# A change to a kernel

A Trainium2 kernel in raw Bass. Each change is traced through the code before it is run; then its result is given, and at the end why.

## The inputs

From the reference program:

~~~python
kernel_name = 'mk_gnn_resnorm_d1_gnn_r64_184bc8'
_drawn_inputs = setup_inputs
def setup_inputs(seed: int=0):
    np.random.seed(seed)
    _w = jnp.asarray
    def _rec_inputs():
        import jax
        import jax.numpy as jnp
        _gk = jax.random.key(seed)
        x = -0.0003713 + 1 * jax.random.normal(jax.random.fold_in(_gk, 1), (50000, 256), jnp.float32)
        src = jax.random.randint(jax.random.fold_in(_gk, 2), (25000,), 0, 50000, jnp.int32)
        dst = jnp.minimum((50000 * jax.random.uniform(jax.random.fold_in(_gk, 3), (25000,)) ** 2.0).astype(jnp.int32), 49999)
        _o = jnp.argsort(dst, stable=True)
        src = src[_o]
        dst = dst[_o]
        return (x, src, dst)
    x, src, dst = _rec_inputs()
    def _L0_gnn_setup():
        import jax, jax.numpy as jnp
        import numpy as np
        N = 50000
        E = 500000
        D = 256
        key = jax.random.key(seed)
        ks = jax.random.split(key, 12)
        s = 0.02
        x = jax.random.normal(ks[0], (N, D), dtype=jnp.float32)
        edge_index = jax.random.randint(ks[1], (2, E), 0, N, dtype=jnp.int64)
        W1 = jax.random.normal(ks[2], (D, 2 * D), dtype=jnp.float32) * s
        b1 = jax.random.normal(ks[3], (D,), dtype=jnp.float32) * s
        W2 = jax.random.normal(ks[4], (D, D), dtype=jnp.float32) * s
        b2 = jax.random.normal(ks[5], (D,), dtype=jnp.float32) * s
        w_ih = jax.random.normal(ks[6], (3 * D, D), dtype=jnp.float32) * s
        w_hh = jax.random.normal(ks[7], (3 * D, D), dtype=jnp.float32) * s
        b_ih = jax.random.normal(ks[8], (3 * D,), dtype=jnp.float32) * s
        b_hh = jax.random.normal(ks[9], (3 * D,), dtype=jnp.float32) * s
        gamma = jnp.ones((D,), dtype=jnp.float32)
        beta = jnp.zeros((D,), dtype=jnp.float32)
        return {'x': x, 'edge_index': edge_index, 'W1': W1, 'b1': b1, 'W2': W2, 'b2': b2, 'w_ih': w_ih, 'w_hh': w_hh, 'b_ih': b_ih, 'b_hh': b_hh, 'gamma': gamma, 'beta': beta}
    _L0_gnn_all = _L0_gnn_setup()
    _L0_gnn_in = {k: v for k, v in _L0_gnn_all.items() if k in ('W1', 'b1', 'W2', 'b2', 'w_ih', 'w_hh', 'b_ih', 'b_hh', 'gamma', 'beta')}
    del _L0_gnn_all
    return {'x': x, 'src': src, 'dst': dst, 'L0_gnn_W1': _L0_gnn_in['W1'], 'L0_gnn_b1': _L0_gnn_in['b1'], 'L0_gnn_W2': _L0_gnn_in['W2'], 'L0_gnn_b2': _L0_gnn_in['b2'], 'L0_gnn_w_ih': _L0_gnn_in['w_ih'], 'L0_gnn_w_hh': _L0_gnn_in['w_hh'], 'L0_gnn_b_ih': _L0_gnn_in['b_ih'], 'L0_gnn_b_hh': _L0_gnn_in['b_hh'], 'L0_gnn_gamma': _L0_gnn_in['gamma'], 'L0_gnn_beta': _L0_gnn_in['beta']}
def setup_inputs(seed=0):
    import zlib
    import numpy as np
    out = dict(_drawn_inputs(seed))
    spreads = {'L0_gnn_gamma': (1.0, 0.2), 'L0_gnn_beta': (0.0, 0.1)}
    factors = {'L0_gnn_W1': 7.12,
     'L0_gnn_b1': 8.0,
     'L0_gnn_W2': 6.92,
     'L0_gnn_b2': 8.0,
     'L0_gnn_w_ih': 6.696,
     'L0_gnn_b_ih': 5.35,
     'L0_gnn_b_hh': 8.0}
    for name, (base, spread) in spreads.items():
        noise = np.random.default_rng([zlib.crc32(name.encode()), seed]).standard_normal(out[name].shape)
        drawn = base * np.exp(spread * noise) if base else spread * noise
        out[name] = jnp.asarray(drawn.astype(out[name].dtype))
    for name, factor in factors.items():
        out[name] = (out[name] * factor).astype(out[name].dtype)
    return out
~~~

## The kernel

This version passes the check below. Parts that the changes do not touch are left out, as marked.

~~~python
from contextlib import ExitStack
import numpy as np
import concourse.bass as bass
from concourse import mybir
P = 128
D = 256
KC = D // P
G3 = 3 * D
NODES = 50000
EDGES = 25000
BLOCKS = 392
PAIRS = BLOCKS // 2
NODES_PAD = BLOCKS * P
TILES = 196
EDGES_PAD = TILES * P
QUAD = 4
SPAN = QUAD * P
LAG = 2 * QUAD
QU = 4
UNROLL = 2 * QU
# ... lines 21 to 29 stand in the diff
EMPTY = float(1 << 20)
T_LOW = 8
CODE_EXP = 127 + 10 - 24
EPS_LN = 1e-5
EPS_CNT = 1e-8
C_IDENT, C_FROM, C_IOTA = 0, P, 2 * P
C_BLOCK = 3 * P
C_CODE = C_BLOCK + BLOCKS
C_PART = C_CODE + TILES
C_ROW = C_PART + 1
C_SLOT = C_ROW + TILES
C_ALL = C_SLOT + P
# ... lines 42 to 54 left out
def gnn_layer(nc, x, xt, src, dst, w1t, b1, w2, b2, wiht, whht, bih, bhh, gamma, beta, consts, out):
    f32, f32r, i32 = mybir.dt.float32, mybir.dt.float32r, mybir.dt.int32
    fp16 = mybir.dt.float16
    ACT, ALU = mybir.ActivationFunctionType, mybir.AluOpType
    ctx = ExitStack()
    with ctx:
        def sb(name, shape, dt=f32, until=ctx):
            return until.enter_context(nc.sbuf_tensor(name, shape, dt))
        def sem(name):
            return ctx.enter_context(nc.semaphore(name))
        def sems(name, n):
            return [sem(f"{name}{i}") for i in range(n)]
        messages = nc.dram_tensor("messages", [EDGES_PAD, ROW], f32, kind="Internal").ap()
# ... lines 68 to 71 left out
        cst = sb("cst", [P, C_ALL])
        ident = cst[:, C_IDENT:C_IDENT + P]
        from_here, every, iota = (sb(n, [P, P], fp16) for n in ("from_here", "every", "iota"))
        slots = sb("slots", [P, P], fp16)
        blocks = sb("blocks", [P, BLOCKS], fp16)
        iota1 = sb("iota1", [P, P])
        srci, dsti = sb("srci", [P, TILES], i32), sb("dsti", [P, TILES], i32)
        blkf, locf, ranks = (sb(n, [P, TILES]) for n in ("blkf", "locf", "ranks"))
        slot_row = sb("slot_row", [P, BLOCKS], i32)
        slot_used = sb("slot_used", [P, BLOCKS])
        rcount = sb("rcount", [P, BLOCKS])
        whh = sb("whh", [P, KC, G3])
        wxh, wxl = sb("wxh", [P, KC, G3], f32r), sb("wxl", [P, KC, G3], f32r)
        bias_hn = sb("bias_hn", [P, D], f32r)
        bias_rows = sb("bias_rows", [P, ROW], f32r)
        ones = sb("ones", [P, P], f32r)
        gammab, betab = sb("gammab", [P, D]), sb("betab", [P, 2 * D])
# ... lines 89 to 94 stand in the diff
        before, put = sb("before", [P, ROW], f32r, until=early), sb("put", [P, ROW], f32r, until=early)
        total = sb("total", [P, 2, G3], until=early)
        bias_c, bias_gate = sb("bias_c", [P, G3], until=early), sb("bias_gate", [P, G3], until=early)
# ... lines 98 to 107 stand in the diff
        src_now, dst_now = sb("src_now", [P, 2, XE], i32, until=early), sb("dst_now", [P, 2, XE], i32, until=early)
        ohb, oha = sb("ohb", [P, 2, BLOCKS], fp16, until=early), sb("oha", [P, 1, P], fp16, until=early)
        ohl = sb("ohl", [P, 2, P], fp16, until=early)
        up_to_tile, later = sb("up_to_tile", [P, 2], until=early), sb("later", [P, 2], until=early)
# ... lines 112 to 119 stand in the diff
        w2s, b2s = sb("w2s", [P, KC, D], until=setup), sb("b2s", [P, KC], until=setup)
        b2b = sb("b2b", [P, KC, P], until=setup)
        wih = sb("wih", [P, KC, G3], until=setup)
        parity, place, pairi, loci = (sb(n, [P, TILES], i32, until=setup) for n in ("parity", "place", "pairi", "loci"))
        blkt = sb("blkt", [P, 2, P], fp16, until=setup)
        pairf, parityf = sb("pairf", [P, TILES], until=setup), sb("parityf", [P, TILES], until=setup)
        setup.close()
        msg = sb("msg", [P, EU, ROW], f32r, until=early)
        early.close()
        xs, xts = sb("xs", [P, QU, 2 * D]), sb("xts", [P, QU, 2 * D])
# ... lines 130 to 136 stand in the diff
        xh, xl = sb("xh", [P, QU, D], f32r), sb("xl", [P, QU, D], f32r)
        st1, ag1 = sb("st1", [P, QU, 2, 6]), sb("ag1", [P, QU, 2, 2])
        usum, nm2, sq2 = (sb(n, [P, QU, 2]) for n in ("usum", "nm2", "sq2"))
        ve1, ve2, rs1, rs2, nmr = (sb(n, [P, QU, 2]) for n in ("ve1", "ve2", "rs1", "rs2", "nmr"))
        uu, yy = sb("uu", [P, QU, 2 * D]), sb("yy", [P, QU, 2 * D])
        pn = [ctx.enter_context(nc.psum_tensor(f"banks{i}", [P, 2, 2, 512], f32)) for i in range(2)]
        pe_t, p_cum = pn[0][:, 0, 0, :], pn[0][:, 0, 1, :]
        p_tab, p_cnt = pn[0][:, 1, 0, :], pn[0][:, 1, 1, :]
        p_hid, p_g = pn[1][:, 0, :, :], pn[1][:, 1, :, :]
        ld_e, ld_c, ld_w1, ld_w = sem("ld_e"), sem("ld_c"), sem("ld_w1"), sem("ld_w")
        idx_ready, w1_hi, w1_ready = sem("idx_ready"), sem("w1_hi"), sem("w1_ready")
        wx_hi, wx_lo = sem("wx_hi"), sem("wx_lo")
        b2_ready, wc_mm, wc_hi, wc_lo = sem("b2_ready"), sem("wc_mm"), sem("wc_hi"), sem("wc_lo")
        rb_mm, rb_cp, rb_step, rb_ready = sem("rb_mm"), sem("rb_cp"), sem("rb_step"), sem("rb_ready")
        cn_ready, cn_mm, cn_cp, cn_put = sem("cn_ready"), sem("cn_mm"), sem("cn_cp"), sem("cn_put")
        idx_now = sem("idx_now")
        got_src, got_dst, e_stored = sems("got_src", XE), sems("got_dst", XE), sems("e_stored", EU)
        e_xt, e_hi, e_lo = sem("e_xt"), sem("e_hi"), sem("e_lo")
        e_hid, e_sil, e_sh, e_sl = sems("e_hid", KC), sems("e_sil", KC), sems("e_sh", KC), sems("e_sl", KC)
        e_g, e_gh, e_gl, e_loc = sems("e_g", 2), sems("e_gh", 2), sems("e_gl", 2), sem("e_loc")
        e_oh, e_cum, e_rank, e_one, e_tab = (sem(n) for n in ("e_oh", "e_cum", "e_rank", "e_one", "e_tab"))
        bt_mm, bt_cp, bt_put, e_later, e_slot = sem("bt_mm"), sem("bt_cp"), sem("bt_put"), sem("e_later"), sem("e_slot")
        got_near = sems("got_near", 2)
# ... lines 160 to 166 stand in the diff
        v_idx, v_got, v_one, v_sum, v_prev = (sem(n) for n in ("v_idx", "v_got", "v_one", "v_sum", "v_prev"))
# ... lines 168 to 174 stand in the diff
            if not isinstance(value, int) or value > 0:
                eng.wait_ge(s, value)
        def need_apart(eng, passed, s, value):
            need(eng, s, value)
            eng.sem_inc(passed)
        def slot(g, u):
            return g * 8 + u
# ... lines 182 to 185 left out
        def has_tile(g, u):
            return not isinstance(g, int) or 0 <= slot(g, u) < TILES
# ... lines 188 to 191 left out
        def edge_slots(eng, part, first=0, also=None):
# ... lines 193 to 203 left out
        def nth(q, u):
            return (q if isinstance(q, int) else q - u) // QU + (0 if isinstance(q, int) else u // QU)
        def duo(q, u):
            return q // 2 + 1 if isinstance(q, int) else (q - u) // 2 + u // 2 + 1
        def node_turns(eng, parts, first, last):
            def step(q, u):
                for part, lag in parts:
                    if not isinstance(q, int) or 0 <= q + lag < PAIRS:
                        part(q + lag, (u + lag) % QU)
            head = UNROLL * (-(min(lag for _, lag in parts) // UNROLL) + 1)
            tail = (PAIRS - max(lag for _, lag in parts)) // UNROLL * UNROLL
            for q in range(first, head):
                step(q, q % QU)
            with eng.Fori(head // UNROLL, tail // UNROLL) as g:
                for v in range(UNROLL):
                    step(g * UNROLL + v, v % QU)
            for q in range(tail, PAIRS + last):
                step(q, q % QU)
# ... lines 222 to 231 left out
        def _(sp):
# ... lines 233 to 263 left out
            def store_messages(g, u):
                g, u = ago(g, u, LAG)
                if has_tile(g, u):
# ... lines 267 to 270 left out
                    sp.dma_start(messages[bass.ds(t * P, P), :], msg[:, u % EU, :].bitcast(f32))\
                        .then_inc(e_stored[u % EU], 16)
# ... lines 273 to 280 left out
            with sp.If(n_levels > 1):
                sp.wait_ge(cn_put, 16 * len(CHUNKS))
                sp.sem_inc(v_cn)
                sp.wait_ge(v_zero, 4)
                for c in range(len(CHUNKS)):
                    store_counts(sp, c)
                with sp.Fori(0, PAIRS) as q:
                    for h in range(2):
                        sp.wait_ge(v_init, q * 2 + (h + 1))
                        sp.dma_start(sums[h][bass.ds(q * P, P), :], put[:, :].bitcast(f32)).then_inc(v_put, 16)
                        need_apart(sp, sp_passed, v_put, q * 32 + (16 * h + 16))
                sp.wait_ge(cn_put, 32 * len(CHUNKS))
                with sp.Fori(0, n_levels) as lv:
                    with sp.Fori(0, PAIRS) as q:
                        for h in range(2):
                            n = lv * BLOCKS + q * 2 + h
                            sp.dma_start(before[:, :].bitcast(f32), sums[h][bass.ds(q * P, P), :]).then_inc(v_prev, 16)
                            need_apart(sp, sp_passed, v_add, n + 1)
                            sp.dma_start(sums[h][bass.ds(q * P, P), :], put[:, :].bitcast(f32)).then_inc(v_put, 16)
                            need_apart(sp, sp_passed, v_put, n * 16 + 16 * (BLOCKS + 1))
                sp.sem_inc(v_done)
            x_pairs = x.rearrange("(r h) d -> r (h d)", h=2)
# ... lines 303 to 309 stand in the diff
                need(sp, S["n_mm"], q - QU + 1)
                sp.dma_start(xts[:, u, :], xt[bass.ds(q * P, P), :]).then_inc(got_xt[u], 16)
            def load_rows(q, u):
                need(sp, S["n_diff"], q - QU + 1)
                need(sp, S["n_xb"], q - QU + 1)
                sp.dma_start(xs[:, u, :], x_pairs[bass.ds(q * P, P), :]).then_inc(got_x[u], 16)
            def store_y(q, u):
# ... lines 317 to 324 stand in the diff
            nc.gpsimd.indirect_dma_start(
                out=dst_tile, out_offset=None, in_=rows,
                in_offset=bass.IndirectOffsetOnAxis(ap=table, axis=0),
                bounds_check=bound, oob_is_err=False).then_inc(done, 16)
        @block.gpsimd
        def _(pool):
            last_row = pool.to_reg(EDGES_PAD - 1)
            last_place = pool.to_reg(SLOTS * BLOCKS - 1)
            nc.gpsimd.memset(slot_row[:, :], int(EMPTY)).then_inc(st_empty, 1)
            pool.wait_ge(ld_e, 32)
            def rows_to_place(t0, earlier, side):
                need(pool, placed[side], 16 * XE * earlier)
                nc.gpsimd.tensor_copy(row_now[:, side * XE:side * XE + XE], row_of[:, bass.ds(t0, XE)]).then_inc(idx_now, 1)
# ... lines 338 to 343 left out
            def indices(t0, turn_no, side, earlier=None):
# ... lines 345 to 348 left out
                nc.gpsimd.tensor_copy(src_now[:, side, :], srci[:, bass.ds(t0, XE)]).then_inc(idx_now, 1)
                nc.gpsimd.tensor_copy(dst_now[:, side, :], dsti[:, bass.ds(t0, XE)]).then_inc(idx_now, 1)
# ... lines 351 to 366 left out
                    else:
                        rows_to_place((n - 1) * XE, (n + 1) // 2 - 1, (n + 1) % 2)
                gather_edges(n * XE, n, n % 2, then, place=n >= 2)
# ... lines 370 to 375 stand in the diff
            with pool.Fori(2, E_TURNS // 2 - 1) as g:
                for side in range(2):
                    def then():
# ... lines 379 to 395 left out
            for u in range(QU // 2, QU):
                for h in range(2):
                    nc.gpsimd.tensor_copy(mg[:, u, h, :], bias_rows[:, :].bitcast(f32)).then_inc(mg_zero, 1)
            pool.wait_ge(tab_ready, 1)
            pool.wait_ge(mg_zero, 2 * QU)
            for u in range(EU):
                pool.wait_ge(e_stored[u], 16 * (TILES // EU))
# ... lines 403 to 414 stand in the diff
                        if summed:
                            nc.gpsimd.dma_start(to, sums[h][bass.ds(q * P, P), :])\
                                .then_inc(got_m[2 * u + h], 16)
                        else:
                            gather(to, rows_now[:, 2 * u + h:2 * u + h + 1], messages, got_m[2 * u + h], last_row)
                def x_lo(q, u):
                    if not isinstance(q, int) or q >= 5:
                        pool.wait_ge(S["n_tg"], q - 3)
                    pool.wait_ge(S["n_xh"], q + 1)
                    need(pool, S["n_mm"], q - QU + 1)
                    nc.gpsimd.tensor_tensor(out=xl[:, u, :], in0=xts[:, u, D:2 * D], in1=xh[:, u, :].bitcast(f32),
                                            op=ALU.subtract).then_inc(S["n_xl"], 1)
                def add_beta(q, u):
                    need(pool, S["n_u"], q - QU + 1)
                    pool.wait_ge(got_x[u], 16 * (nth(q, u) + 1))
                    nc.gpsimd.tensor_tensor(out=xb[:, u, :], in0=xs[:, u, :], in1=betab[:, :], op=ALU.add)\
                        .then_inc(S["n_xb"], 1)
                def inv_std1(q, u):
                    if u % 2 == 1:
                        pool.wait_ge(S["n_v1"], duo(q, u))
                        need(pool, S["n_u"], q - QU + 1)
# ... lines 436 to 447 left out
                node_turns(pool, ((inv_std1, -2), (inv_std2, -5), (x_lo, 1), (add_beta, -2), (gather_rows, 4), (copy_rows, 5)), first=-5, last=5)
# ... lines 449 to 451 left out
            with pool.If(n_levels > 1):
                with pool.Fori(0, n_levels) as lv:
                    with pool.Fori(0, BLOCKS) as b:
                        n = lv * BLOCKS + b
                        pool.wait_ge(v_rows, lv + 1)
                        pool.wait_ge(v_sum, n + 1)
                        nc.gpsimd.tensor_copy(rows_now[:, 0:1], slot_row[:, bass.ds(b, 1)]).then_inc(v_idx, 1)
# ... lines 459 to 465 stand in the diff
        @block.scalar
        def _(act):
            act.wait_ge(ld_w1, 16)
            nc.scalar.activation(w1h[:, :, :], stage[:, :, :], ACT.Copy).then_inc(w1_hi, 1)
            act.wait_ge(bt_mm, 1)
            nc.scalar.activation(blkt[:, 0, :], p_g[:, 0, 0:P], ACT.Copy).then_inc(bt_cp, 1)
            nc.scalar.activation(blkt[0:TILES - P, 1, :], p_g[0:TILES - P, 0, P:2 * P], ACT.Copy).then_inc(bt_cp, 1)
            def edge_hi(g, u):
                t, k = slot(g, u), quad(g, u)
                act.wait_ge(e_xt, t + 1)
                need(act, e_hid[1], k - 1)
                nc.scalar.activation(eh[:, u // QUAD, :, (u % QUAD) * P:(u % QUAD + 1) * P],
                                     pe_t.rearrange("p (c e) -> p c e", c=2 * KC), ACT.Copy).then_inc(e_hi, 1)
# ... lines 479 to 488 left out
            def edge_message_hi(g, u, part):
# ... lines 490 to 493 left out
                nc.scalar.activation(msg[:, u % EU, n0:n1], p_g[:, part, 0:n1 - n0], ACT.Copy).then_inc(e_gh[part], 1)
# ... lines 495 to 538 left out
            def x_hi(q, u):
                act.wait_ge(got_xt[u], 16 * (nth(q, u) + 1))
                need(act, S["n_mm"], q - QU + 1)
                nc.scalar.activation(xh[:, u, :], xts[:, u, D:2 * D], ACT.Copy).then_inc(S["n_xh"], 1)
            def gates(q, u, h):
                act.wait_ge(S[f"n_g{h}"], q + 1)
                need(act, S["n_zd"], q - 1)
                nc.scalar.activation(rz[:, u % 2, h, :], pn[u % 2][:, h, 0, :], ACT.Sigmoid).then_inc(S[f"n_rz{h}"], 1)
            def gates0(q, u):
                gates(q, u, 0)
            def gates1(q, u):
                gates(q, u, 1)
            def mean_scale(q, u):
                for h in range(2):
                    act.wait_ge(S[f"n_sg{h}"], q + 1)
# ... lines 554 to 556 left out
            def tanh(q, u):
                act.wait_ge(S["n_npre"], q + 1)
                need(act, S["n_xn"], q - 1)
                nc.scalar.activation(nt[:, u % 2, :], npre[:, u % 2, :], ACT.Tanh).then_inc(S["n_tanh"], 1)
            def last_norm(q, u):
                act.wait_ge(S["n_nmr"], q + 1)
                need(act, n_stored[u], 16 * nth(q, u))
                for h in range(2):
                    last = nc.scalar.activation(yy[:, u, h * D:(h + 1) * D], uu[:, u, h * D:(h + 1) * D],
                                                ACT.Identity, bias=nmr[:, u, h:h + 1], scale=rs2[:, u, h:h + 1])
                last.then_inc(S["n_y"], 1)
            def squares(q, u):
                act.wait_ge(S["n_nm2"], q + 1)
                need(act, S["n_v2"], q - QU + 1)
                for h in range(2):
# ... lines 572 to 579 stand in the diff
            dve.wait_ge(ld_c, 16)
            nc.vector.tensor_copy(from_here[:, :], cst[:, C_FROM:C_FROM + P]).then_inc(idx_ready, 1)
            nc.vector.memset(every[:, :], 1.0).then_inc(idx_ready, 1)
            nc.vector.tensor_copy(iota[:, :], cst[:, C_IOTA:C_IOTA + P]).then_inc(idx_ready, 1)
            nc.vector.tensor_copy(slots[:, :], cst[:, C_SLOT:C_SLOT + P]).then_inc(idx_ready, 1)
            nc.vector.tensor_copy(blocks[:, :], cst[:, C_BLOCK:C_BLOCK + BLOCKS]).then_inc(idx_ready, 1)
            nc.vector.tensor_scalar(iota1[:, :], cst[:, C_IOTA:C_IOTA + P], 1.0, None, ALU.add).then_inc(idx_ready, 1)
# ... lines 587 to 591 left out
            nc.vector.tensor_copy(row_of[:, :], cst[:, C_ROW:C_ROW + TILES]).then_inc(st_empty, 1)
# ... lines 593 to 597 left out
            nc.vector.scalar_tensor_tensor(out=blkf[:, :], in0=pairf[:, :], scalar=2.0, in1=parityf[:, :],
                                           op0=ALU.mult, op1=ALU.add).then_inc(idx_ready, 1)
            nc.vector.tensor_scalar(locf[:, :], loci[:, :], 1.0, None, ALU.add).then_inc(idx_ready, 1)
# ... lines 601 to 629 left out
            def edge_one_hots(g, u):
# ... lines 631 to 636 left out
                nc.vector.tensor_scalar(ohl[:, u % 2, :], iota[:, :], 1.0, locf[:, bass.ds(t, 1)],
                                        ALU.add, ALU.is_equal).then_inc(e_one, 1)
                need(dve, placed[u // XE], g * (16 * XE))
                dve.wait_ge(e_slot, t + 1)
                nc.vector.scalar_tensor_tensor(out=place_now[:, u:u + 1], in0=ranks[:, bass.ds(t, 1)], scalar=float(BLOCKS),
                                               in1=blkf[:, bass.ds(t, 1)], op0=ALU.mult, op1=ALU.add).then_inc(e_place, 1)
            def edge_silu_lo(g, u):
# ... lines 644 to 648 left out
                need(dve, e_g[1], k * QUAD - QUAD)
                nc.vector.tensor_tensor(sill[:, side, m, :], sil[:, m, :], silh[:, side, m, :].bitcast(f32),
                                        ALU.subtract).then_inc(e_sl[m], 1)
            def edge_message_lo(g, u, part):
                t = slot(g, u)
                n0, n1 = ((0, 2 * D), (2 * D, G3))[part]
                dve.wait_ge(e_gh[part], t + 1)
                nc.vector.tensor_tensor(msg[:, u % EU, HALF + n0:HALF + n1], p_g[:, part, 0:n1 - n0],
# ... lines 657 to 663 stand in the diff
                    edge_rank(g, u)
                    edge_one_hots(g, u)
                    edge_lo(g, u)
# ... lines 667 to 693 left out
            empty, first_row, row, summed = (slot_parts[:, k, :] for k in range(4))
            def table_fields(step):
                nc.vector.tensor_scalar(slot_used[:, :], p_tab[:, 0:BLOCKS], 0.0, None, ALU.is_gt).then_inc(step, 1)
                nc.vector.tensor_scalar(empty, p_tab[:, 0:BLOCKS], 0.0, EMPTY, ALU.is_equal, ALU.mult).then_inc(step, 1)
# ... lines 698 to 702 left out
            def table_rows(step, n, done):
# ... lines 704 to 706 left out
                nc.vector.scalar_tensor_tensor(out=row, in0=low, scalar=float(P), in1=place_,
                                               op0=ALU.mult, op1=ALU.add).then_inc(step, 1)
                dve.wait_ge(step, n + 7)
                nc.vector.tensor_tensor(summed, first_row, row, ALU.add).then_inc(step, 1)
                dve.wait_ge(step, n + 8)
                nc.vector.tensor_tensor(slot_row[:, :], summed, empty, ALU.add).then_inc(done, 1)
            TABLE_STEPS = 8
            hn_all, c_lo, c_hi = total[:, 0, 2 * D:G3], total[:, 1, :], put[:, 0:G3]
            b_hi, b_lo = before[:, 0:D], before[:, D:2 * D].bitcast(f32)
            def bias_step(n):
                if n == QUAD:
                    nc.vector.memset(bias_rows[:, :].bitcast(f32), 0.0).then_inc(rb_step, 1)
# ... lines 719 to 726 stand in the diff
                    nc.vector.tensor_tensor(b_lo, hn_all, b_hi.bitcast(f32), ALU.subtract).then_inc(rb_step, 1)
                if n == QUAD + 2:
                    dve.wait_ge(rb_cp, 2)
                    nc.vector.tensor_scalar(c_lo, bias_c[:, :], ident[:, SLOTS:SLOTS + 1], None, ALU.mult).then_inc(rb_step, 1)
# ... lines 731 to 737 stand in the diff
                    nc.vector.scalar_tensor_tensor(out=bias_hn[:, :], in0=b_hi.bitcast(f32), scalar=ident[:, 0:1],
                                                   in1=b_lo, op0=ALU.mult, op1=ALU.add).then_inc(rb_ready, 1)
                if n == QUAD + 4:
                    dve.wait_ge(rb_step, 7)
                    nc.vector.tensor_copy(c_hi, c_lo).then_inc(rb_step, 1)
                if n == QUAD + 5:
                    dve.wait_ge(rb_step, 8)
                    nc.vector.tensor_copy(bias_rows[:, 0:G3], c_hi.bitcast(f32)).then_inc(rb_step, 1)
                if n == QUAD + 6:
                    dve.wait_ge(rb_step, 9)
                    nc.vector.tensor_tensor(bias_rows[:, HALF:HALF + G3], c_lo, c_hi.bitcast(f32), ALU.subtract)\
                        .then_inc(rb_ready, 1)
            def tail(n):
# ... lines 751 to 757 left out
                if n == TILES + 3:
                    dve.wait_ge(st_got, 16)
                    nc.vector.tensor_scalar(slot_used[:, :], slot_row[:, :], float(EDGES_PAD), None, ALU.is_lt)\
                        .then_inc(tab_ready, 1)
                if n == TILES + 4:
# ... lines 763 to 767 left out
                    nc.vector.tensor_scalar(levi[:, :], levf[:, :], 521.0, 65536.0, ALU.mult, ALU.add).then_inc(lv_top, 1)
# ... lines 769 to 773 left out
            edge_slots(dve, edge_slot, first=QUAD, also=tail)
            dve.wait_ge(lv_ready, 1)
            n_levels = dve.value_load(levels[0:1, 0:1], min_val=1, max_val=MAX_LEVELS)
# ... lines 777 to 783 stand in the diff
                        last = nc.vector.tensor_scalar(count_rows[:, c, r, :], cst[:, C_IOTA:C_IOTA + P], float(SLOTS + r),
                                                       None, ALU.is_equal)
                    last.then_inc(v_zero, 1)
                def first_sums(b, stored):
                    need(dve, v_put, stored)
                    nc.vector.tensor_scalar(total[:, 0, :], bias_c[:, :], edges_of[:, bass.ds(b, 1)], None, ALU.mult)\
                        .then_inc(v_acc, 1)
                    dve.wait_ge(v_acc, b * 3 + 1)
                    nc.vector.scalar_tensor_tensor(out=total[:, 1, :], in0=bias_gate[:, :],
                                                   scalar=at_least_1[:, bass.ds(b, 1)], in1=total[:, 0, :],
                                                   op0=ALU.mult, op1=ALU.add).then_inc(v_acc, 1)
                    dve.wait_ge(v_acc, b * 3 + 2)
                    nc.vector.tensor_copy(put[:, 0:G3], total[:, 1, :]).then_inc(v_acc, 1)
# ... lines 797 to 802 left out
                with dve.Fori(0, n_levels) as lv:
                    with dve.Fori(0, TILES) as t:
                        dve.wait_ge(v_tab, lv * TILES + t + 1)
                        nc.vector.tensor_scalar(ohb[:, 0, :], blocks[:, :], blkf[:, bass.ds(t, 1)], None,
                                                ALU.is_equal).then_inc(v_oh, 1)
                        nc.vector.tensor_scalar(oha[:, 0, :], slots[:, :], ranks[:, bass.ds(t, 1)],
                                                cst[:, bass.ds(C_CODE + t, 1)], ALU.is_equal, ALU.mult)\
# ... lines 810 to 812 left out
                    table_rows(v_step, lv * (TABLE_STEPS + 1), v_rows)
                    nc.vector.tensor_scalar(ranks[:, :], ranks[:, :], float(-SLOTS), None, ALU.add).then_inc(v_step, 1)
                    need_apart(dve, dve_passed, v_step, (lv + 1) * (TABLE_STEPS + 1))
# ... lines 816 to 824 stand in the diff
                        nc.vector.tensor_tensor(total[:, 0, :], sums_now, before[:, 0:G3].bitcast(f32), ALU.add)\
                            .then_inc(v_acc, 1)
                        dve.wait_ge(v_acc, n * 3 + (3 * BLOCKS + 1))
                        nc.vector.tensor_tensor(total[:, 1, :], total[:, 0, :], before[:, HALF:HALF + G3].bitcast(f32),
                                                ALU.add).then_inc(v_acc, 1)
                        dve.wait_ge(v_acc, n * 3 + (3 * BLOCKS + 2))
                        nc.vector.tensor_copy(put[:, 0:G3], total[:, 1, :]).then_inc(v_acc, 1)
# ... lines 832 to 847 stand in the diff
                dve.wait_ge(S["n_mm"], q + 1)
                nc.vector.tensor_tensor(rhn[:, u % 2, :, :], rz[:, u % 2, :, 0:D], pn[u % 2][:, :, 1, D:2 * D], ALU.mult)\
                    .then_inc(S["n_rhn"], 1)
            def n_input(q, u):
                dve.wait_ge(S["n_rhn"], q + 1)
                need(dve, S["n_tanh"], q - 1)
                nc.vector.tensor_tensor(npre[:, u % 2, :].rearrange("p (h d) -> p h d", h=2), rhn[:, u % 2, :, :],
                                        pn[u % 2][:, :, 1, 0:D], ALU.add).then_inc(S["n_npre"], 1)
            def subtract_n(q, u):
                dve.wait_ge(S["n_tanh"], q + 1)
                dve.wait_ge(got_x[u], 16 * (nth(q, u) + 1))
                nc.vector.tensor_tensor(diff[:, u % 2, :], xs[:, u, :], nt[:, u % 2, :], ALU.subtract)\
                    .then_inc(S["n_diff"], 1)
            def z_diff(q, u):
                dve.wait_ge(S["n_diff"], q + 1)
                nc.vector.tensor_tensor(zd[:, u % 2, :].rearrange("p (h d) -> p h d", h=2), rz[:, u % 2, :, D:2 * D],
                                        diff[:, u % 2, :].rearrange("p (h d) -> p h d", h=2), ALU.mult)\
                    .then_inc(S["n_zd"], 1)
            def x_new(q, u):
                dve.wait_ge(S["n_zd"], q + 1)
                need(dve, S["n_sq2"], q - QU + 1)
                nc.vector.tensor_tensor(xn[:, u, :], zd[:, u % 2, :], nt[:, u % 2, :], ALU.add).then_inc(S["n_xn"], 1)
            def scale_gamma(q, u):
                dve.wait_ge(S["n_a1"], q + 1)
                for h in range(2):
                    last = nc.vector.scalar_tensor_tensor(
                        out=tg[:, u % 2, h * D:(h + 1) * D], in0=xn[:, u, h * D:(h + 1) * D],
                        scalar=ag1[:, u, h, 0:1], in1=gammab[:, :], op0=ALU.subtract, op1=ALU.mult)
                last.then_inc(S["n_tg"], 1)
            def residual(q, u):
# ... lines 878 to 881 left out
                for h in range(2):
                    last = nc.vector.scalar_tensor_tensor(
# ... lines 884 to 886 left out
                last.then_inc(S["n_u"], 1)
            def minus_mean(q, u):
                dve.wait_ge(S["n_u"], q + 1)
                need(dve, S["n_nmr"], q - QU + 1)
                nc.vector.tensor_scalar(nm2[:, u, :], usum[:, u, :], -1.0 / D, None, ALU.mult).then_inc(S["n_nm2"], 1)
# ... lines 892 to 895 left out
            def shift(q, u):
                dve.wait_ge(S["n_r2"], duo(q, u))
                need(dve, S["n_y"], q - QU + 1)
                nc.vector.tensor_tensor(nmr[:, u, :], nm2[:, u, :], rs2[:, u, :], ALU.mult).then_inc(S["n_nmr"], 1)
            def stats1(q, u):
                dve.wait_ge(S["n_xn"], q + 1)
                for h in range(2):
                    last = nc.vector.bn_stats(st1[:, u, h, :], xn[:, u, h * D:(h + 1) * D])
                last.then_inc(S["n_s1"], 1)
            def aggregate1(q, u):
                need_apart(dve, dve_passed, S["n_s1"], q + 1)
                for h in range(2):
                    last = nc.vector.bn_aggr(ag1[:, u, h, :], st1[:, u, h, :])
                last.then_inc(S["n_a1"], 1)
            def var_eps1(q, u):
                if u % 2 == 1:
                    dve.wait_ge(S["n_a1"], q + 1)
# ... lines 913 to 919 stand in the diff
            def mm(out_, lhsT, rhs, start, stop, skip=False):
                return nc.tensor.matmul(out_, lhsT, rhs, start=start, stop=stop, skip_group_check=skip)
            pe.wait_ge(ld_c, 16)
            pe.wait_ge(idx_ready, N_IDX)
            nc.tensor.transpose(p_g[:, 0, 0:P], blkf[:, 0:P], ident)
            nc.tensor.transpose(p_g[0:TILES - P, 0, P:2 * P], blkf[:, P:TILES], ident).then_inc(bt_mm, 1)
            def edge_transpose(g, u):
                t, nth_ = slot(g, u), quad(g, u) + 1
                pe.wait_ge(got_src[u % XE], 16 * nth_)
                pe.wait_ge(got_dst[u % XE], 16 * nth_)
                need(pe, e_lo, t)
                for c in range(2 * KC):
                    tile = (xsrc if c < KC else xdst)[:, u % XE, (c % KC) * P:(c % KC + 1) * P]
                    last = nc.tensor.transpose(pe_t[:, c * P:(c + 1) * P], tile, ident)
                last.then_inc(e_xt, 1)
            def edge_counted(g, u, first=False):
                pe.wait_ge(e_oh, slot(g, u) + 1)
                need(pe, e_rank, slot(g, u))
                mm(p_cum[:, 0:BLOCKS], every[:, :], ohb[:, u % 2, :], first, True, True).then_inc(e_cum, 1)
            def edge_table(g, u, first=False):
                t = slot(g, u)
                pe.wait_ge(e_one, t + 1)
                mm(p_cnt[:, 0:BLOCKS], ohl[:, u % 2, :], ohb[:, u % 2, :], first, True, True).then_inc(e_tab, 1)
            def edge_hidden(g, u):
# ... lines 944 to 950 left out
                for c in range(c0, c0 + KC):
# ... lines 952 to 954 left out
                    last = mm(o, wl, eh[:, side, c, :], False, c == 2 * KC - 1, True)
                if c0 == KC:
                    last.then_inc(e_hid[m], 1)
            def edge_project(g, u):
# ... lines 959 to 962 left out
                for part, (n0, n1) in enumerate(((0, 2 * D), (2 * D, G3))):
                    need(pe, e_gl[part], t)
                    o = p_g[:, part, 0:n1 - n0]
                    for m in range(KC):
# ... lines 967 to 969 left out
                        last = mm(o, l, wsh[:, m, n0:n1], False, m == KC - 1, True)
# ... lines 971 to 986 left out
            for i in range(KC):
                for c, (n0, n1) in enumerate(((0, 2 * D), (2 * D, G3))):
                    for o in range(KC):
                        last = mm((p_hid, p_g)[i][:, c, 0:n1 - n0], w2s[:, o, i * P:(i + 1) * P], wih[:, o, n0:n1],
# ... lines 991 to 994 left out
            for c, (n0, n1) in enumerate(((0, 2 * D), (2 * D, G3))):
                for o in range(KC):
                    last = mm(p_hid[:, c, 0:n1 - n0], b2b[:, o, :], wih[:, o, n0:n1], o == 0, o == KC - 1)
# ... lines 998 to 1001 left out
            def tail(n):
                if n == TILES + 3:
                    pe.wait_ge(lv_top, 1)
                    mm(p_cum[0:1, 0:P], top[:, :], ident, True, True).then_inc(lv_row, 1)
                if n == TILES + 4:
                    pe.wait_ge(cn_ready, 2)
                    for of, bank in ((edges_of, p_cnt), (at_least_1, p_tab)):
                        for c, (b0, b1) in enumerate(CHUNKS):
                            last = nc.tensor.transpose(bank[0:b1 - b0, c * P:(c + 1) * P], of[:, b0:b1], ident)
                        last.then_inc(cn_mm, 1)
            edge_slots(pe, edge_slot, first=QUAD, also=tail)
            pe.wait_ge(rb_ready, 2)
            def segment_products(h, set_, one_hots, rows):
                for part, (n0, n1) in enumerate(((0, 2 * D), (2 * D, G3))):
                    o = set_[:, h, part, 0:n1 - n0]
                    mm(o, one_hots, rows[:, n0:n1], True, False, True)
                    last = mm(o, one_hots, rows[:, HALF + n0:HALF + n1], False, True, True)
                return last
# ... lines 1020 to 1025 left out
            with pe.If(n_levels > 1):
                pe.sem_inc(v_tab)
                pe.sem_inc(v_sum)
                with pe.Fori(0, n_levels) as lv:
                    def level_tile(t, first):
                        pe.wait_ge(v_oh, (lv * TILES + t) * 2 + 2)
                        mm(p_tab[:, 0:BLOCKS], oha[:, 0, :], ohb[:, 0, :], first, True, True).then_inc(v_tab, 1)
                    level_tile(0, True)
                    with pe.Fori(1, TILES) as t:
# ... lines 1035 to 1047 stand in the diff
                else:
                    pe.wait_ge(S["n_xl"], q + 1)
                pe.wait_ge(S[f"n_sc{h}"], q + 1)
                o = pn[u % 2]
                def with_x(to, n0, n1):
                    for c in range(KC):
                        if h == 0:
                            last = mm(to, xts[:, u, c * P:(c + 1) * P], whh[:, c, n0:n1], False, c == KC - 1, True)
                        else:
                            hi, lo = (t[:, u, c * P:(c + 1) * P] for t in (xh, xl))
                            mm(to, hi, wxh[:, c, n0:n1], False, False, True)
                            mm(to, hi, wxl[:, c, n0:n1], False, False, True)
                            last = mm(to, lo, wxh[:, c, n0:n1], False, c == KC - 1, True)
# ... lines 1061 to 1066 left out
            def products1(q, u):
                node_products(q, u, 1).then_inc(S["n_mm"], 1)
# ... lines 1069 to 1097 left out
~~~

## The check

Each version is built for the chip and then run in the instruction-level simulator with its race detector on. The run must end, and the outputs must be finite and agree with the reference within bounds. A version can fail by a data race, a semaphore race, a deadlock, NaN or inf, wrong values, a read of memory that it has not written, or a refusal by the build. The simulator fills memory that was never written with NaN and refuses most reads of bytes that still belong to an earlier tile.

## Change 1, to the kernel above

~~~diff
--- before.py
+++ after.py
@@ -21,9 +21,9 @@
 TURNS = PAIRS // QU
 XE = 4
 EU = 4
-LOC = G3
-HALF = G3 + 4
-ROW = 2 * HALF
+HALF = G3
+HOT = 2 * G3
+ROW = HOT + P
 SLOTS = P - 2
 NEVER = -32000.0
 MAX_LEVELS = 200
@@ -89,6 +89,7 @@
         warm = sb("warm", [P, 1])
         rows_now = sb("rows_now", [P, 2 * QU], i32)
         halves = sb("halves", [P, 4])
+        zeros = sb("zeros", [P, 2, P])
         top, levf, levi = sb("top", [P, 1]), sb("levf", [1, 1]), sb("levi", [1, 1], i32)
         levels = sb("levels", [1, 1], i32)
         early = ExitStack()
@@ -98,10 +99,13 @@
         edges_of, at_least_1 = sb("edges_of", [P, BLOCKS], until=early), sb("at_least_1", [P, BLOCKS], until=early)
         count_rows = sb("count_rows", [P, 4, 2, P], until=early)
         slot_bits, slot_parts = sb("slot_bits", [P, 3, BLOCKS], i32, until=early), sb("slot_parts", [P, 4, BLOCKS], until=early)
+        oh_level = sb("oh_level", [P, P], f32r, until=early)
         eh, el = (sb(n, [P, 2, 2 * KC, SPAN], f32r, until=early) for n in ("eh", "el"))
         sil = sb("sil", [P, KC, SPAN], until=early)
         w1h, w1l = (sb(n, [P, 2 * KC, D], f32r, until=early) for n in ("w1h", "w1l"))
         xsrc, xdst = (sb(n, [P, XE, D], until=early) for n in ("xsrc", "xdst"))
+        near = sb("near", [P, 2, SPAN], fp16, until=early)
+        same = sb("same", [P, P], fp16, until=early)
         silh, sill = (sb(n, [P, 2, KC, SPAN], f32r, until=early) for n in ("silh", "sill"))
         wsh, wsl = sb("wsh", [P, KC, G3], f32r, until=early), sb("wsl", [P, KC, G3], f32r, until=early)
         b1s = sb("b1s", [P, KC], until=early)
@@ -112,8 +116,6 @@
         place_now = sb("place_now", [P, 2 * XE], i32, until=early)
         row_now = sb("row_now", [P, 2 * XE], i32, until=early)
         row_of = sb("row_of", [P, TILES], i32, until=early)
-        near = sb("near", [P, 2, SPAN], fp16, until=early)
-        same = sb("same", [P, P], fp16, until=early)
         picked = sb("picked", [P, BLOCKS], fp16, until=early)
         setup = ExitStack()
         stage = sb("stage", [P, 2 * KC, D], until=setup)
@@ -130,7 +132,6 @@
         xb, xn = sb("xb", [P, QU, 2 * D]), sb("xn", [P, QU, 2 * D])
         nt, diff, zd = (sb(n, [P, 2, 2 * D]) for n in ("nt", "diff", "zd"))
         mg = sb("mg", [P, QU, 2, ROW], f32r)
-        oh = sb("oh", [P, QU, 2, P], f32r)
         rz = sb("rz", [P, 2, 2, 2 * D])
         rhn, npre = sb("rhn", [P, 2, 2, D]), sb("npre", [P, 2, 2 * D])
         tg = sb("tg", [P, 2, 2 * D])
@@ -160,7 +161,7 @@
         e_place, placed, st_empty, st_put, st_got = sem("e_place"), sems("placed", 2), sem("st_empty"), sem("st_put"), sem("st_got")
         pool_passed, dve_passed, sp_passed = sem("pool_passed"), sem("dve_passed"), sem("sp_passed")
         tab_ready, rc_step, rc_ready = sem("tab_ready"), sem("rc_step"), sem("rc_ready")
-        node_const, mg_zero = sem("node_const"), sem("mg_zero")
+        node_const, mg_zero, zeros_ready = sem("node_const"), sem("mg_zero"), sem("zeros_ready")
         lv_top, lv_row, lv_ready = sem("lv_top"), sem("lv_row"), sem("lv_ready")
         v_init, v_cn = sem("v_init"), sem("v_cn")
         v_zero, v_oh, v_tab, v_step, v_rows = (sem(n) for n in ("v_zero", "v_oh", "v_tab", "v_step", "v_rows"))
@@ -168,7 +169,7 @@
         v_acc, v_add, v_put, v_done = (sem(n) for n in ("v_acc", "v_add", "v_put", "v_done"))
         got_c = sems("got_c", QU)
         got_x, got_xt, got_m, n_stored = sems("got_x", QU), sems("got_xt", QU), sems("got_m", 2 * QU), sems("n_stored", QU)
-        names = ("n_oh n_sg0 n_sg1 n_sc0 n_sc1 n_g0 n_g1 n_mm n_rz0 n_rz1 n_rhn n_npre n_tanh n_diff n_xb n_zd n_xn"
+        names = ("n_clear n_sg0 n_sg1 n_sc0 n_sc1 n_g0 n_g1 n_mm n_rz0 n_rz1 n_rhn n_npre n_tanh n_diff n_xb n_zd n_xn"
                  " n_xh n_xl n_s1 n_a1 n_v1 n_r1 n_tg n_u n_nm2 n_sq2 n_v2 n_r2 n_nmr n_y").split()
         S = {n: sem(n) for n in names}
         def need(eng, s, value):
@@ -303,7 +304,7 @@
             out_pairs = out.rearrange("(r h) d -> r (h d)", h=2)
             def load_counts(q, u):
                 need(sp, S["n_sg1"], q - QU + 1)
-                sp.dma_start(oh[SLOTS:P, u, :, :].bitcast(f32),
+                sp.dma_start(mg[SLOTS:P, u, :, HOT:ROW].bitcast(f32),
                              counts[:, bass.ds(q * (2 * P), 2 * P)].rearrange("r (h l) -> r h l", h=2)).then_inc(got_c[u], 16)
             def load_x(q, u):
                 need(sp, S["n_xl"], q - QU + 1)
@@ -317,8 +318,8 @@
                 sp.wait_ge(S["n_y"], q + 1)
                 sp.dma_start(out_pairs[bass.ds(q * P, P), :], yy[:, u, :]).then_inc(n_stored[u], 16)
             sp.wait_ge(cn_put, 16 * len(CHUNKS))
-            sp.wait_ge(tab_ready, 1)
-            node_turns(sp, ((store_y, -8), (load_counts, 3), (load_x, 3), (load_rows, 2)), first=-4, last=8)
+            sp.wait_ge(mg_zero, 2 * QU)
+            node_turns(sp, ((store_y, -8), (load_counts, 4), (load_x, 3), (load_rows, 2)), first=-4, last=8)
             for s in range(QU):
                 sp.wait_ge(n_stored[s], 16 * TURNS)
         def gather(dst_tile, table, rows, done, bound=None):
@@ -370,6 +371,7 @@
             indices(0, 0, 0)
             turn(0)
             nc.gpsimd.memset(halves[:, :], -0.5).then_inc(node_const, 1)
+            nc.gpsimd.memset(zeros[:, :, :], 0.0).then_inc(zeros_ready, 1)
             pool.wait_ge(st_put, 16)
             for n in range(1, 5):
                 turn(n)
@@ -403,12 +405,17 @@
             def node_stage(summed):
                 def copy_rows(q, u):
                     if u % 2 == 0 and not summed:
-                        need(pool, S["n_oh"], q - QU + 2)
+                        if not isinstance(q, int) or q >= QU:
+                            for v in range(4):
+                                pool.wait_ge(got_m[2 * u + v], 16 * nth(q, u))
                         nc.gpsimd.tensor_copy(rows_now[:, 2 * u:2 * u + 4], slot_row[:, bass.ds(2 * q, 4)])\
                             .then_inc(idx_now, 1)
                 def gather_rows(q, u):
                     if u % 2 == 0 and not summed:
                         pool.wait_ge(idx_now, N_PLACED + duo(q, u))
+                    need(pool, S["n_clear"], q - QU + 1)
+                    if summed:
+                        pool.wait_ge(got_c[u], 16 * (nth(q, u) + 1))
                     for h in range(2):
                         to = mg[:, u, h, :].bitcast(f32)
                         need_apart(pool, pool_passed, S[f"n_sg{h}"], q - QU + 1)
@@ -459,7 +466,6 @@
                         need_apart(pool, pool_passed, v_idx, n + 1)
                         gather(mg[:, 0, 0, :].bitcast(f32), rows_now[:, 0:1], messages, v_got, last_row)
                 pool.wait_ge(v_done, 1)
-                pool.wait_ge(tab_ready, 2)
                 node_stage(True)
             with pool.Else():
                 node_stage(False)
@@ -572,8 +578,14 @@
                     last = nc.scalar.activation(xn[:, u, h * D:(h + 1) * D], uu[:, u, h * D:(h + 1) * D], ACT.Square,
                                                 bias=nm2[:, u, h:h + 1], accum_out=sq2[:, u, h:h + 1])
                 last.then_inc(S["n_sq2"], 1)
+            def clear_one_hots(q, u):
+                if not isinstance(q, int) or q >= QU:
+                    for h in range(2):
+                        act.wait_ge(S[f"n_sg{h}"], q - QU + 1)
+                    nc.scalar.activation(mg[0:SLOTS, u, :, HOT:ROW], zeros[0:SLOTS, :, :], ACT.Copy).then_inc(S["n_clear"], 1)
+            act.wait_ge(zeros_ready, 1)
             act.wait_ge(rc_ready, 1)
-            node_turns(act, ((tanh, -1), (gates0, 0), (mean_scale, 1), (x_hi, 2), (gates1, 0), (last_norm, -7), (squares, -4)), first=-2, last=7)
+            node_turns(act, ((tanh, -1), (gates0, 0), (mean_scale, 1), (x_hi, 2), (gates1, 0), (last_norm, -7), (squares, -4), (clear_one_hots, 5)), first=-2, last=7)
         @block.vector
         def _(dve):
             dve.wait_ge(ld_e, 32)
@@ -657,7 +669,8 @@
                                         msg[:, u % EU, n0:n1].bitcast(f32), ALU.subtract).then_inc(e_gl[part], 1)
             def edge_local(g, u):
                 need(dve, e_stored[u % EU], 16 * quad(g, u))
-                nc.vector.tensor_copy(msg[:, u % EU, LOC:LOC + 1], locf[:, bass.ds(slot(g, u), 1)]).then_inc(e_loc, 1)
+                nc.vector.tensor_scalar(msg[:, u % EU, HOT:ROW], iota1[:, :], locf[:, bass.ds(slot(g, u), 1)], None,
+                                        ALU.is_equal).then_inc(e_loc, 1)
             def edge_slot(g, u):
                 here = has_tile(g, u)
                 if here:
@@ -719,8 +732,6 @@
                     nc.vector.tensor_copy(b_hi, hn_all).then_inc(rb_step, 1)
                 if n == QUAD + 1:
                     dve.wait_ge(rb_mm, 1)
-                    nc.vector.memset(msg[:, :, LOC:HALF].bitcast(f32), 0.0).then_inc(node_const, 1)
-                    nc.vector.memset(msg[:, :, HALF + G3:ROW].bitcast(f32), 0.0).then_inc(node_const, 1)
                     nc.vector.tensor_tensor(bias_gate[:, 0:2 * D], bias_gate[:, 0:2 * D], total[:, 0, 0:2 * D], ALU.add)\
                         .then_inc(rb_step, 1)
                     dve.wait_ge(rb_step, 2)
@@ -731,7 +742,7 @@
                     dve.wait_ge(rb_step, 4)
                     nc.vector.tensor_scalar(b_lo, b_lo, ident[:, 1:2], None, ALU.mult).then_inc(rb_step, 1)
                 if n == QUAD + 3:
-                    dve.wait_ge(node_const, 3)
+                    dve.wait_ge(node_const, 1)
                     dve.wait_ge(rb_step, 6)
                     nc.vector.scalar_tensor_tensor(out=c_lo, in0=bias_gate[:, :], scalar=ident[:, P - 1:P], in1=c_lo,
                                                    op0=ALU.mult, op1=ALU.add).then_inc(rb_step, 1)
@@ -777,7 +788,7 @@
             with dve.If(n_levels > 1):
                 nc.vector.memset(put[:, :].bitcast(f32), 0.0).then_inc(v_zero, 1)
                 dve.wait_ge(v_zero, 1)
-                nc.vector.tensor_copy(put[:, LOC:LOC + 1], cst[:, C_PART:C_PART + 1]).then_inc(v_zero, 1)
+                nc.vector.tensor_copy(put[:, HOT:ROW], ident).then_inc(v_zero, 1)
                 dve.wait_ge(v_cn, 1)
                 for r in range(2):
                     for c in range(len(CHUNKS)):
@@ -816,9 +827,8 @@
                     with dve.Fori(0, BLOCKS) as b:
                         n = lv * BLOCKS + b
                         dve.wait_ge(v_got, n * 16 + 16)
-                        nc.vector.tensor_scalar(oh[:, 0, 0, :], iota1[:, :], mg[:, 0, 0, LOC:LOC + 1].bitcast(f32),
-                                                slot_used[:, bass.ds(b, 1)], ALU.is_equal, ALU.mult)\
-                            .then_inc(v_one, 1)
+                        nc.vector.tensor_scalar(oh_level[:, :], mg[:, 0, 0, HOT:ROW].bitcast(f32),
+                                                slot_used[:, bass.ds(b, 1)], None, ALU.mult).then_inc(v_one, 1)
                         dve.wait_ge(v_sum, n + 2)
                         dve.wait_ge(v_prev, n * 16 + 16)
                         sums_now = pn[1][:, 0, :, :].rearrange("p k n -> p (k n)")[:, 0:G3]
@@ -832,16 +842,6 @@
                         dve.wait_ge(v_acc, n * 3 + (3 * BLOCKS + 3))
                         nc.vector.tensor_tensor(put[:, HALF:HALF + G3], total[:, 1, :], put[:, 0:G3].bitcast(f32),
                                                 ALU.subtract).then_inc(v_add, 1)
-                nc.vector.memset(slot_used[:, :], 1.0).then_inc(tab_ready, 1)
-                dve.wait_ge(tab_ready, 2)
-            def one_hot(q, u):
-                for h in range(2):
-                    need(dve, S[f"n_sg{h}"], q - QU + 1)
-                    dve.wait_ge(got_m[2 * u + h], 16 * (nth(q, u) + 1))
-                    last = nc.vector.tensor_scalar(oh[0:SLOTS, u, h, :], iota1[0:SLOTS, :],
-                                                   mg[0:SLOTS, u, h, LOC:LOC + 1].bitcast(f32),
-                                                   slot_used[0:SLOTS, bass.ds(q * 2 + h, 1)], ALU.is_equal, ALU.mult)
-                last.then_inc(S["n_oh"], 1)
             def gated_h(q, u):
                 dve.wait_ge(S["n_rz0"], q + 1)
                 dve.wait_ge(S["n_rz1"], q + 1)
@@ -913,7 +913,7 @@
                     nc.vector.tensor_scalar(ve1[:, u - 1:u + 1, :], ag1[:, u - 1:u + 1, :, 1], EPS_LN, None, ALU.add)\
                         .then_inc(S["n_v1"], 1)
             node_turns(dve, ((gated_h, -1), (aggregate1, -2), (n_input, -1), (shift, -7), (var_eps2, -5), (var_eps1, -2), (residual, -4), (minus_mean, -4),
-                             (subtract_n, -1), (z_diff, -1), (x_new, -1), (one_hot, 2), (scale_gamma, -3), (stats1, -1)),
+                             (subtract_n, -1), (z_diff, -1), (x_new, -1), (scale_gamma, -3), (stats1, -1)),
                        first=-2, last=7)
         @block.tensor
         def _(pe):
@@ -1035,13 +1035,13 @@
                         level_tile(t, False)
                     with pe.Fori(0, BLOCKS) as b:
                         pe.wait_ge(v_one, lv * BLOCKS + b + 1)
-                        segment_products(0, pn[1], oh[:, 0, 0, :], mg[:, 0, 0, :]).then_inc(v_sum, 1)
+                        segment_products(0, pn[1], oh_level[:, :], mg[:, 0, 0, :]).then_inc(v_sum, 1)
             def segment_sum(q, u):
-                pe.wait_ge(S["n_oh"], q + 1)
-                pe.wait_ge(got_c[u], 16 * (nth(q, u) + 1))
                 need(pe, S["n_npre"], q - 1)
                 for h in range(2):
-                    segment_products(h, pn[u % 2], oh[:, u, h, :], mg[:, u, h, :]).then_inc(S[f"n_sg{h}"], 1)
+                    pe.wait_ge(got_c[u], 16 * (nth(q, u) + 1))
+                    pe.wait_ge(got_m[2 * u + h], 16 * (nth(q, u) + 1))
+                    segment_products(h, pn[u % 2], mg[:, u, h, HOT:ROW], mg[:, u, h, :]).then_inc(S[f"n_sg{h}"], 1)
             def node_products(q, u, h):
                 if h == 0:
                     pe.wait_ge(got_xt[u], 16 * (nth(q, u) + 1))
~~~

### Trace

**Step 1. The diff, hunk by hunk.**
- Constants: `HALF = G3` = 768, `HOT` = 1536, `ROW` = 1664 (was 1544); `LOC` goes.
- `zeros` [P,2,P] is new, 1024 B.
- `oh_level` is added to `early`; `near` and `same` move up behind `xsrc, xdst`.
- `oh` goes.
- Semaphores: `zeros_ready` added, `n_oh` becomes `n_clear`.
- `load_counts` writes `mg[SLOTS:P, u, :, HOT:ROW]`, lag 3 to 4; SP waits `mg_zero` instead of `tab_ready`.
- Pool: memset of `zeros`; new waits in `copy_rows` and `gather_rows`; the `tab_ready` 2 wait goes.
- Scalar: `clear_one_hots`, lag 5.
- Vector: `edge_local` stores a one-hot row; msg memsets go; `node_const` 3 becomes 1; `put[:, HOT:ROW]` takes `ident`; the level one-hot reads `mg`; `one_hot` goes.
- Tensor: `segment_products` takes `oh_level` or `mg[:, u, h, HOT:ROW]`.

**Step 2. Which branch runs?** `dst` follows 50000·u². If the blocks follow `dst`, nodes 0 to 255 receive about sqrt(256/50000)·25000 ≈ 1790 edges, split by parity into about 895 per block. With 126 slots that is about 8 levels, so `n_levels > 1` holds and `node_stage(True)` runs. `node_stage(False)` is built only.

**Step 3. Message row coverage.** Do removed memsets leave holes in `msg`? The parts write 0:768; `HALF + n0:HALF + n1` writes 768:1536; `edge_local` writes 1536:1664. All 1664 columns are written. `iota1` is local index + 1 and `locf` is `loci` + 1, so the one lands in column `loci`. `mg` starts as a copy of `bias_rows`, which `nc.vector.memset(bias_rows...)` zeroes over its whole width, HOT included. No unwritten byte is read there.

**Step 4. Overlays.** Does the wider `mg` land on something alive? Offsets from the start of `early`: before and put 6656 each → 13312; total → 19456; bias_c, bias_gate → 25600; edges_of, at_least_1 → 28736; count_rows → 32832; slot_bits, slot_parts → 43808; oh_level → 44320; eh, el → 77088; sil → 81184; w1h, w1l → 89376; xsrc, xdst → 97568; near → 99616.

Node side: xs, xts, xb, xn take 32768; nt, diff, zd → 45056; `mg` 8·6656 = 53248 → 98304.

So `mg`, which receives bias rows before the levels, starts 736 bytes above the end of `oh_level`, and every tensor the level loop visibly needs below it is clear. Its top 736 bytes cover `near[:, 0, 0:368]`, which the last quad (48, even) uses. The writer is Pool's copy for u=3, h=1. Its preceding waits and the readers of `near` are in lines left out. Pool's copies already had to follow the last transposes and hidden products through w1h, xsrc and xdst, and those follow `e_lo`, issued on Vector after `edge_rank` and `edge_one_hots`. No fault is visible; a residual doubt remains.

**Step 5. Space.** Tensors before `early` come to about 46.9 KB, early to about 132.6 KB, msg to 26624 B: about 206.1 KB. The Trainium skill's SBUF page gives about 208 KiB usable. Some 6 KB remain. The node side ends near 144 KB of offset, below msg's end.

**Step 6. Level loop.** Does a stale one-hot in a skipped row count? `oh_level` is `mg[:, 0, 0, HOT:ROW]` times `slot_used[:, b]`, so an empty slot gives zero, and its stale message is finite. Block n: Pool waits `v_sum` n+1 (Tensor seeded one, so product n−1 is done), gathers, Vector waits `v_got` n·16+16, writes `oh_level`, increments `v_one`; Tensor waits n+1. The next write of `oh_level` follows the next gather, which follows that product. WAR is closed by `pool.wait_ge(v_sum, n + 1)`.

**Step 7. Sums rows.** `put` is memset, waited on, then `put[:, HOT:ROW]` gets `ident`; `v_zero` totals 1+1+2 = 4, SP's value. Later writes reach only 0:768 and 768:1536, so the identity survives every store. In the node stage the product with identity returns each row, partitions 126 and 127 included.

**Step 8. Two DMAs on one region.** `load_counts` writes partitions 126 and 127 of HOT, and the summed DMA writes all partitions. Is the pair ordered? `pool.wait_ge(got_c[u], 16 * (nth(q, u) + 1))` precedes the sums DMA. Trip q=0: 16; q=4: 32. SP's next load into u waits `n_sg1` ≥ q−3, and Tensor had waited both `got_c` and `got_m`. Ordered, and `got_c` never has two DMAs in flight. Counts hold the same identity rows anyway.

**Step 9. Clearing.** Scalar clears `mg[0:SLOTS]` for q ≥ 4 after both `n_sg` reach q−3, so Tensor's reads are over. Partitions 0:126 do not meet SP's 126:128. `gather_rows` waits `n_clear` ≥ q−3: q=4 needs 1, which clear 4 gives; q=195 needs 192, which is 195−4+1. Reading f32 `zeros` and writing f32r on Scalar is legal; `zeros_ready` orders the memset.

**Step 10. Deadlock.** At Scalar step s, clear(s+5) waits for segment sum s+1, already waited for by `mean_scale`(s+1). Pool step s gathers s+4, needing clear(s+4) from Scalar step s−1. That step needs gates(s−1), squares(s−5) and last_norm(s−8), fed by `x_lo`(s−1) and the inverse deviations Pool issued by step s−2. SP step s loads counts s+4, needing segment sum s, whose gather was Pool step s−4, and store s−8. No cycle. Starts: SP first=−4 with lag 4 begins at q=0; Scalar begins at q=3, skipped below QU; Pool begins at −1, skipped. Last trips are covered by `last`.

**Step 11. Removed waits.** `tab_ready` 2 had its setter and both waits removed. SP's `mg_zero` wait orders the bias copies before counts; in the run branch SP has also followed every `v_add`, so the early tensors under xs and xts are finished. `node_const` now has one visible increment and one visible wait of 1. Vector's lags are all ≤ −1, so its opening steps are empty and it still covers pair 195.

**Step 12. Weighing.** No printed line yields a failure. The riskiest new access is the sums DMA over the counts bytes in `mg`, closed by the `got_c` wait in `gather_rows`; the `near` overlap rests partly on unseen lines. The forecast is a pass.

Verdict before the run: it passes the check (chance of passing: 77 in 100).

### Result

The version failed with a data race.

~~~text
RaceCondition: Single-core race (core 0)
WRITE(mg) without proper synchronization with prior op WRITE(mg) that updates got_c0 to 16, but this WRITE only waited on got_c0 >= 0. Both are SDMA packets (numbered per (queue, engine) ring, over the whole run, in the order their producers registered them): prior is packets on HWDGE queue of SP (qSPDynamicHW) engines 0,1 (#264 on engine 0); current is packets on SWDGE queue 0 (qPoolDynamic) engines 0,1,2,3,4,5,6,7,8,9,10,11,12,13,14,15 (#589 on engine 0): different DMA queues, and nothing but a waited semaphore orders packets across queues. Remedy: wait the earlier DMA's semaphore before iss [cut]
Prior Instruction I-407 :  SP DMACopy wait:S[mg_zero]>=8 out=[dt.float32@mg_set+1678848:[[13312, 2], [1664, 2], [1, 128]]] in=[dt.float32@counts_set:[[50176, 2], [128, 2], [1, 128]]] queue=qSPDynamicHW mode=Copy oob_is_err=True cce_op=AluOpType.bypass single_packet=False ant_dge_precooked=True  update:S[got_c0]+=16
Current Instruction I-2233 :  PL DMACopy out=[dt.float32@mg_set:[[13312, 128], [1, 1664]]] in=[dt.float32@messages_set:[[1664, 25088], [1, 1664]], dt.int32@rows_now_set:[[8, 128], [1, 1]], R[Pool_val_25087_854]] queue=qPoolDynamic mode=Copy oob_is_err=False cce_op=AluOpType.bypass single_packet=False ant_dge_precooked=False  update:S[got_m0]+=16
~~~

## Trying a fix

The prior write is SP's `load_counts`, which puts partitions 126 and 127 of `mg[..., HOT:ROW]` in place and raises `got_c0` to 16. The current write is Pool's gather from `messages`, raising `got_m0`: 128 partitions by 1664 columns, so it names the same bytes. Only `node_stage(False)` issues it, so the path that step 2 called built only is reached. `gather_rows` waits `got_c[u]` only under `if summed:`, hence "only waited on got_c0 >= 0". The queues differ and no semaphore joins them. Moving the counts from `oh` into `mg` set it off. One repair is to order each gather after its pair's counts DMA. The wait already printed does that for both paths and keeps the full-height gather. The message is cut in its remedy. The level gather uses `v_got` and precedes `v_done`.

~~~diff
--- before.py
+++ after.py
@@ -415,6 +415,5 @@
                         pool.wait_ge(idx_now, N_PLACED + duo(q, u))
                     need(pool, S["n_clear"], q - QU + 1)
-                    if summed:
-                        pool.wait_ge(got_c[u], 16 * (nth(q, u) + 1))
+                    pool.wait_ge(got_c[u], 16 * (nth(q, u) + 1))
                     for h in range(2):
                         to = mg[:, u, h, :].bitcast(f32)
~~~

Pair q's gather now follows pair q's counts. SP's load for q+4 waits `n_sg1` at q+1, after Tensor waited `got_m`, so the opposite order is closed too, and `got_c[u]` cannot rise early. No cycle appears: SP loads counts s+4 in the same step as Pool gathers s+4, without needing that gather. The remaining risk is that rows 126 and 127 rely on out-of-range indices from left-out lines, or that a later fault was hidden. Chance of passing: 82 in 100.

The patched version passed the check.

The run confirms that the order supplied by the `got_c` wait suffices for the check, with `n_clear` and the `n_sg` waits in place; the patched version was not run on a chip. It orders the two declared writes and keeps the whole change. If the gather skips partitions 126 and 127, the two DMAs write no common byte, so on a chip the wait changes no value and the patch only quiets the check. Ordering was also not the only repair: a gather limited to partitions `0:SLOTS` would not name the count bytes at all. The wait gives up the overlap of a pair's counts DMA with its message gather. The values also rest on the gather leaving the count rows alone, a reliance the wait does not remove. No other printed place needs mending.

## Why change 1 failed

The deciding rule is in the message and agrees with the Trainium skill's page "DMA: Bandwidth & Descriptors": only a waited completion semaphore orders DMAs on different queues. In the passing kernel the counts went to `oh[SLOTS:P, ...]`, a tensor that no gather wrote.

On a chip, likely only the checker objects. The count partitions carry the bias rows copied into `mg`, which survive only if the gather skips those rows; `EMPTY` exceeds `EDGES_PAD - 1` and `oob_is_err=False` (not run).

The trace in hindsight. Step 2 went wrong: "`node_stage(False)` is built only". It took the blocks to follow `dst`, although the kernel maps `src` to a block, in lines left out, obtained about 895 edges per block, and dismissed a branch that the kernel chooses at run time.

Step 8 asked the right question, whether the two DMAs are ordered, but closed it with `pool.wait_ge(got_c[u], 16 * (nth(q, u) + 1))`, which is indented under `if summed:`. Reading the `else` beside it, with `to = mg[:, u, h, :]`, would have shown a write over the counts with no such wait.

Step 11 leaned on the same premise: "SP has also followed every `v_add`" does not hold when the levels are skipped. Step 12 repeated the closing line for the sums DMA alone, and its "No printed line yields a failure" was false. The wait that Step 8 quoted is the one that the patched version applies to both branches.

To carry over. When a change moves one DMA's destination inside a tensor that another queue's DMA writes, compare the declared footprints and the completion waits in every branch that issues the second DMA, including one that the inputs seem to exclude.
